# A change to a kernel

A Trainium2 kernel in raw Bass. Each change is traced through the code before it is run; then its result is given, and at the end why.

## The inputs

From the reference program:

~~~python
kernel_name = 'mk_prb_d1_jaxref_r8_a2012c'
_drawn_inputs = setup_inputs
def setup_inputs(seed: int=0):
    np.random.seed(seed)
    _w = jnp.asarray
    def _L0_attn_setup():
        import jax, jax.numpy as jnp
        import numpy as np
        NUM_HEADS = 16
        EPS = 1e-06
        def _phi(x):
            return jax.nn.elu(x) + 1.0
        key = jax.random.key(seed)
        ks = jax.random.split(key, 5)
        B, L, D = (4, 1024, 128)
        scale = 0.02
        return {'x': jax.random.normal(ks[0], (B, L, D), dtype=jnp.float32), 'Wq': jax.random.normal(ks[1], (D, D), dtype=jnp.float32) * scale, 'Wk': jax.random.normal(ks[2], (D, D), dtype=jnp.float32) * scale, 'Wv': jax.random.normal(ks[3], (D, D), dtype=jnp.float32) * scale, 'Wo': jax.random.normal(ks[4], (D, D), dtype=jnp.float32) * scale}
    _L0_attn_in = _L0_attn_setup()
    def _L0_ffn_setup():
        import jax, jax.numpy as jnp
        import numpy as np
        B, S, D, H, O, E, K = (4, 256, 128, 256, 128, 8, 2)
        key = jax.random.key(seed)
        ks = jax.random.split(key, 8)
        x = jax.random.normal(ks[0], (B, S, D), dtype=jnp.float32)
        gate_w = jax.random.uniform(ks[1], (E, D), dtype=jnp.float32, minval=-1, maxval=1) * np.sqrt(6.0 / D)
        gate_b = jnp.zeros((E,), dtype=jnp.float32)
        w1 = jax.random.uniform(ks[2], (E, D, H), dtype=jnp.float32, minval=-1, maxval=1) * np.sqrt(6.0 / D)
        b1 = jnp.zeros((E, H), dtype=jnp.float32)
        w2 = jax.random.uniform(ks[3], (E, H, O), dtype=jnp.float32, minval=-1, maxval=1) * np.sqrt(6.0 / H)
        b2 = jnp.zeros((E, O), dtype=jnp.float32)
        return {'x': x, 'gate_w': gate_w, 'gate_b': gate_b, 'w1': w1, 'b1': b1, 'w2': w2, 'b2': b2}
    _L0_ffn_in = _L0_ffn_setup()
    _d = {'L0_attn_x': _L0_attn_in['x'], 'L0_attn_Wq': _L0_attn_in['Wq'], 'L0_attn_Wk': _L0_attn_in['Wk'], 'L0_attn_Wv': _L0_attn_in['Wv'], 'L0_attn_Wo': _L0_attn_in['Wo'], 'L0_ffn_gate_w': _L0_ffn_in['gate_w'], 'L0_ffn_gate_b': _L0_ffn_in['gate_b'], 'L0_ffn_w1': _L0_ffn_in['w1'], 'L0_ffn_b1': _L0_ffn_in['b1'], 'L0_ffn_w2': _L0_ffn_in['w2'], 'L0_ffn_b2': _L0_ffn_in['b2']}
    _x0 = _d['L0_attn_x']
    _d['L0_attn_x'] = jax.random.normal(jax.random.fold_in(jax.random.key(seed), 1), (8, 256, 128), dtype=_x0.dtype)
    del _x0
    return _d
def setup_inputs(seed=0):
    import zlib
    import numpy as np
    out = dict(_drawn_inputs(seed))
    spreads = {'L0_ffn_gate_b': (0.0, 0.1), 'L0_ffn_b1': (0.0, 0.1), 'L0_ffn_b2': (0.0, 0.1)}
    factors = {'L0_attn_Wq': 8.0, 'L0_attn_Wk': 8.0, 'L0_attn_Wv': 8.0, 'L0_attn_Wo': 8.0}
    for name, (base, spread) in spreads.items():
        noise = np.random.default_rng([zlib.crc32(name.encode()), seed]).standard_normal(out[name].shape)
        drawn = base * np.exp(spread * noise) if base else spread * noise
        out[name] = jnp.asarray(drawn.astype(out[name].dtype))
    for name, factor in factors.items():
        out[name] = (out[name] * factor).astype(out[name].dtype)
    return out
~~~

## The kernel

This version passes the check below. Parts that the changes do not touch are left out, as marked.

~~~python
from contextlib import ExitStack
import numpy as np
import concourse.bass as bass
from concourse import mybir
F32 = mybir.dt.float32
BF16 = mybir.dt.bfloat16
U32 = mybir.dt.uint32
I32 = mybir.dt.int32
ALU = mybir.AluOpType
ACT = mybir.ActivationFunctionType
AX_X = mybir.AxisListType.X
P = 128
HEADS = 16
TOP = 2
LN_EPS = 1e-5
DEN_EPS = 1e-6
BIAS_OF_KEY = 64
PAIRS = [(1, 4), (1, 2), (2, 3), (0, 3), (0, 7), (0, 2), (0, 4), (3, 4), (4, 7), (2, 7), (2, 4), (4, 6), (5, 6), (2, 6),
         (0, 6), (6, 7), (3, 6), (1, 6), (1, 7), (1, 3), (0, 1), (1, 5), (2, 5), (3, 5), (3, 7), (5, 7), (0, 5), (4, 5)]
NP = len(PAIRS)
def visits_bound(tiles):
    meets = [[len({e for c in PAIRS[a:b + 1] for e in c}) for b in range(NP)] for a in range(NP)]
    best = [meets[0][b] for b in range(NP)]
    best = [max(meets[a][b] for a in range(b + 1)) for b in range(NP)]
    bounds = [max(best)]
    for _ in range(tiles - 1):
        best = [max(best[a] + meets[a][b] for a in range(b + 1)) for b in range(NP)]
        bounds.append(max(best))
    return bounds
def pair_key(i, j):
    return (i + BIAS_OF_KEY) * (j + BIAS_OF_KEY)
def shape_constants(D, E, T, row, wrow):
    rows = np.arange(D)
    head = rows // (D // HEADS)
    tile_of, expert_of = rows // E, rows % E
    visits = visits_bound(T)[-1]
    def every(v):
        return np.broadcast_to(np.asarray(v, dtype=np.float32), (D, len(v)))
    tokens = np.arange(T)
    parts = [
        (rows[:, None] < rows[None, :]).astype(np.float32),
        (head[:, None] == head[None, :]).astype(np.float32),
        (head[:, None] == np.arange(HEADS)[None, :]).astype(np.float32),
        every([pair_key(i, j) for i, j in PAIRS]),
        every(np.arange(E) + BIAS_OF_KEY),
        ((tokens // 2)[None, :] * (2 * P) + rows[:, None] * 2 + (tokens % 2)[None, :]).astype(np.float32),
        np.array([[float(e in c) for c in PAIRS] for e in expert_of], dtype=np.float32),
        (tile_of * P)[:, None].astype(np.float32),
        ((tile_of + 1) * P)[:, None].astype(np.float32),
        every(np.arange(visits)),
    ]
    nowhere = [0, (T - 1) * P, (T - 1) * row + D + 1 + E]
    table = np.stack([expert_of * wrow, tile_of * P, tile_of * row + D + 1 + expert_of], axis=1) - np.array(nowhere)
    parts.append(table.astype(np.float32))
    last = np.zeros((D, 1), dtype=np.float32)
    last[0:3, 0] = nowhere
    parts.append(last)
    return np.ascontiguousarray(np.concatenate(parts, axis=1))
def linear_attention_with_pair_sorted_experts(nc, x, ident_in_dram, wkvg, wq, wo, gate_b, w1b, w2, b2_blocks, consts,
                                              sorted_dram, out):
    B, S, D = x.shape
    E = gate_b.shape[0]
    T = B * S // P
    NBLK = T // 4
    BW = 4 * P
    R = S // P
    KV = 2 * D
    KVG = KV + E
    NV = D + HEADS
    H = 2 * D
    KC = H // P
    WROW = H + KC
    ROW = D + 1 + E + 1
    LOADS, AHEAD = 8, 3
    BOUND = visits_bound(T)
    NI = BOUND[-1]
    NH, NHP, NYP, NW = 4, 3, 3, 6
    assert D == P and R == 2 and NBLK == 4 and E == 8 and NP == E * (E - 1) // 2
    assert sorted_dram.shape == (T * P, ROW)
    PARTS = [(0, 2), (2, 4), (4, 8), (8, 12), (12, 16)]
    NORM_DVE = [[0, 1], [], [], [], []]
    NORM_ACT = [[], [2, 3], [4, 5, 6], [8, 9], [12, 13]]
    NORM_POOL = [[], [], [7], [10, 11], [14, 15]]
    EARLY, LATE = slice(0, 8), slice(8, T)
    PAIR_GROUPS = [(0, 8), (8, 12), (12, 16)]
    XGROUPS = [(0, 2), (2, 4), (4, 8), (8, 12), (12, 16)]
    WARM_UPS = 11
    x_view = x.rearrange("b (p r) d -> p b r d", r=R)
    out_view = out.rearrange("b (p r) d -> p b r d", r=R)
    out_rows = out.rearrange("b s d -> (b s) d")
    sorted_view = sorted_dram.rearrange("(s p) c -> p s c", p=P)
    with ExitStack() as ctx:
        def sb(name, shape, dt=F32):
            return ctx.enter_context(nc.sbuf_tensor(name, shape, dt))
        def sem(name):
            return ctx.enter_context(nc.semaphore(name))
        x_tok = sb("x_tok", [P, T, D])
        xrow = sb("xrow", [P, T, ROW])
        xT = sb("xT", [P, T * P])
        ident_t = sb("ident", [P, P])
        cst = sb("cst", list(consts.shape))
        wkvg_f = sb("wkvg_f", [P, KVG])
        wq_f = sb("wq_f", [P, D])
        wo_f = sb("wo_f", [P, D])
        b2_f = sb("b2_f", list(b2_blocks.shape))
        gate_bias = sb("gate_bias", [P, E])
        w2_all = sb("w2_all", [P, E * WROW])
        w1_now = sb("w1_now", [P, NW, WROW])
        ones = sb("ones", [P, P])
        ones_bf = sb("ones_bf", [P, BW], BF16)
        zero_bf = sb("zero_bf", [P, BW], BF16)
# ... lines 112 to 141 left out
        chosen = sb("chosen", [P, T, TOP, E])
        gated = sb("gated", [P, T, TOP, E])
        gates = sb("gates", [P, T, E])
        gatesT = sb("gatesT", [4 * E, NBLK * P])
        start_of = sb("start_of", [P, NP + 1])
        placed = sb("placed", [P, T, NP])
        picked = sb("picked", [P, T, NP])
# ... lines 149 to 152 left out
        visited = sb("visited", [P, 1])
        order = sb("order", [P, 1])
        is_visit = sb("is_visit", [P, NI])
        table = sb("table", [3, NI], I32)
        xs = sb("xs", [P, T * ROW])
        xsT = sb("xsT", [P, T * P])
        token = sb("token", [P, T], U32)
        h = sb("h", [P, NH, KC, P])
        acc = sb("acc", [P, T * D])
        at = np.cumsum([0, P, NV, NP, E, T, NP, 1, 1, NI, 3, 1]).tolist()
        before = cst[:, at[0]:at[1]]
        kv_mask = cst[:, at[1]:at[2]]
        pair_keys = cst[:, at[2]:at[3]]
# ... lines 166 to 169 left out
        tile_to = cst[:, at[7]:at[8]]
        visit_no = cst[:, at[8]:at[9]]
        table_cols = cst[:, at[9]:at[10]]
        nowhere = cst[0:3, at[10]:at[11]]
        assert at[11] == consts.shape[1]
        banks = ctx.enter_context(nc.psum_tensor("banks", [P, 8, 512], F32))
        xT_ps = [banks[:, i % 2, :] for i in range(len(PARTS))]
        q_ps = [banks[:, i, :] for i in (2, 4, 2, 7)]
        vg_four = [banks[:, i:i + 2, 0:R * (D + E)].rearrange("p b (r n) -> p b r n", r=R) for i in (2, 6, 2, 6)]
        k_ps = [banks[:, i, :].rearrange("p (t d) -> p t d", t=4) for i in (4, 1, 0, 5)]
        rank_ps = banks[:, 5, 0:(T + 1) * NP].rearrange("p (t c) -> p t c", c=NP)
        order_ps = banks[:, 6, 0:1]
        table_ps = banks[0:3, 6, P:P + NI]
        kv_ps = [banks[:, i, :] for i in (6, 7, 6, 6)]
        num_ps = [banks[:, 2:4, :] if k % 2 == 0 else banks[:, 0:2, :] for k in range(NBLK)]
        gatesT_ps = banks[0:4 * E, 5, :]
        attT_ps = banks[:, 4, :]
        wo_ps = [banks[:, 5 if k % 2 == 0 else 7, :] for k in range(NBLK)]
        warm_ps = banks[:, 5, 0:P]
        xsT_ps = [banks[:, n % 2, :] for n in range(len(XGROUPS))]
        h_ps = [banks[:, 2 + i, 0:KC * P] for i in range(NHP)]
        y_ps = [banks[:, i, 0:D] for i in (6, 5, 7)]
        x_in = [sem(f"x_in{i}") for i in range(len(PARTS))]
        ident_in = sem("ident_in")
        consts_in = sem("consts_in")
        gate_b_in = sem("gate_b_in")
        b2_in = sem("b2_in")
        wkvg_in = sem("wkvg_in")
        wq_in = sem("wq_in")
        wo_in = sem("wo_in")
        w2_in = sem("w2_in")
        w1_in = [sem(f"w1_in{i}") for i in range(NW)]
        eps_set = sem("eps_set")
        ones_set = sem("ones_set")
        rows_set = sem("rows_set")
# ... lines 205 to 243 left out
        gate_step = sem("gate_step")
        row_dve_done = sem("row_dve_done")
        gates_done = sem("gates_done")
        gates_dve_done = sem("gates_dve_done")
        gatesT_done = sem("gatesT_done")
        gatesT_copied = sem("gatesT_copied")
        table_step = sem("table_step")
        order_done = sem("order_done")
        table_made = sem("table_made")
        table_done = sem("table_done")
        k_done = sem("k_done")
        kexp_done = sem("kexp_done")
# ... lines 256 to 275 left out
        xsT_dve = sem("xsT_dve")
# ... lines 277 to 280 left out
        acc_done = sem("acc_done")
        out_written = sem("out_written")
        block = ctx.enter_context(nc.Block())
        def blk_cols(k):
            return slice(k * BW, (k + 1) * BW)
        def blk_tiles(k):
            return slice(4 * k, 4 * k + 4)
        def part_cols(i):
            return slice(PARTS[i][0] * P, PARTS[i][1] * P)
        def parts_with(t):
            return sum(t >= a for a, _ in PARTS)
        def normalised(i):
            return [sum(len(n) for n in norm[:i + 1]) for norm in (NORM_DVE, NORM_ACT, NORM_POOL)]
        def pairs_known(t):
            return sum(t >= a for a, _ in PAIR_GROUPS)
        def group_of_visit(i):
            return sum(min(i // 2, T - 1) >= a for a, _ in XGROUPS) - 1
        def offsets_of(engine, row, i, top):
            return nc.values_load_multi_w_load_instructions(
                table[row:row + 1, i:min(i + LOADS, NI)], engines=[engine], min_val=0, max_val=top,
                skip_runtime_bounds_check_because="sums of one-hot picks from a table of offsets")[1]
        W_TOP, T_TOP, G_TOP = (E - 1) * WROW, (T - 1) * P, (T - 1) * ROW + D + 1 + E
        @block.sync
        def _(sp):
            def load_x(i):
                a, b = PARTS[i]
                sp.dma_start(x_tok[:, a:b, :].rearrange("p (b r) d -> p b r d", r=R),
                             x_view[:, a // R:b // R]).then_inc(x_in[i], 16)
            for i in range(len(PARTS)):
                load_x(i)
            sp.dma_start(cst[:], consts).then_inc(consts_in, 16)
            sp.dma_start(gate_bias[:], gate_b.partition_broadcast(P)).then_inc(gate_b_in, 16)
            sp.dma_start(wq_f[:], wq).then_inc(wq_in, 16)
            sp.dma_start(wo_f[:], wo).then_inc(wo_in, 16)
            sp.dma_start(b2_f[:], b2_blocks).then_inc(b2_in, 16)
            sp.dma_start(w2_all[:], w2).then_inc(w2_in, 16)
            def store_base(k):
                sp.wait_ge(res_done, k + 1)
                sp.dma_start(out_view[:, 2 * k:2 * k + 2],
                             res[:, blk_tiles(k), :].rearrange("p (b r) d -> p b r d", r=R)).then_inc(base_out, 16)
            def load_rows(n):
                a, b = XGROUPS[n]
                sp.dma_start(xs[:, a * ROW:b * ROW].rearrange("p (s c) -> p s c", c=ROW), sorted_view[:, a:b, :]
                             ).then_inc(xs_in[n], 16)
            def load_w1(i, woff):
                if i >= NW:
                    sp.wait_ge(h_done, KC * (i - NW + 1))
                sp.dma_start(w1_now[:, i % NW, :], w1b[:, bass.ds(woff, WROW)]).then_inc(w1_in[i % NW], 16)
            sp.wait_ge(table_done, 1)
            woffs = offsets_of(mybir.EngineType.SP, 0, 0, W_TOP)
            for i in range(NW):
                load_w1(i, woffs[i])
            sp.wait_ge(dispatched, 16 * T)
            for n in range(len(XGROUPS)):
                load_rows(n)
            for k in range(NBLK):
                store_base(k)
            for i in range(NW, NI):
                if i % LOADS == 0:
                    woffs = offsets_of(mybir.EngineType.SP, 0, i, W_TOP)
                load_w1(i, woffs[i % LOADS])
            sp.wait_ge(out_written, 16 * T)
        @block.gpsimd
        def _(pool):
# ... lines 345 to 358 left out
            def shift():
                pool.wait_ge(top_done, EARLY.stop)
                nc.gpsimd.tensor_tensor(shifted[:, EARLY, :], top8[:, EARLY, :],
                                        top8[:, EARLY, 0:1].to_broadcast([P, 8, 8]), ALU.subtract).then_inc(shift_done, 1)
            def gate_values():
# ... lines 364 to 372 left out
                pool.wait_ge(gated_done, 1)
                nc.gpsimd.tensor_tensor(xrow[:, EARLY, D + 1:D + 1 + E], gated[:, EARLY, 0, :], gated[:, EARLY, 1, :],
                                        ALU.add).then_inc(row_done, 1)
                nc.gpsimd.tensor_tensor(gates[:, EARLY, :], gated[:, EARLY, 0, :], gated[:, EARLY, 1, :],
                                        ALU.add).then_inc(gates_done, 1)
            def fill_rows():
                pool.wait_ge(consts_in, 16)
                nc.gpsimd.tensor_copy(before_bf[:], before).then_inc(before_set, 1)
                nc.gpsimd.tensor_copy(xrow[:, :, D:D + 1], token_no.unsqueeze(2)).then_inc(rows_set, 1)
                nc.gpsimd.memset(xrow[:, :, ROW - 1:ROW], 0.0).then_inc(rows_set, 1)
                nc.gpsimd.memset(start_of[:, 0:1], 0.0).then_inc(start_set, 1)
            def dispatch(t):
                g = t // 4
                by_dve, by_act, by_pool = normalised(parts_with(t) - 1)
                pool.wait_ge(slot_done, 1 if g == 0 else 2)
                if g < 2:
                    pool.wait_ge(row_done, 1)
                else:
                    pool.wait_ge(row_dve_done, 1)
                pool.wait_ge(rows_set, 2)
                pool.wait_ge(xn_done, by_dve)
                pool.wait_ge(xn_act_done, by_act)
                pool.wait_ge(xn_pool_done, by_pool)
                nc.gpsimd.indirect_dma_start(
                    out=sorted_dram, out_offset=bass.IndirectOffsetOnAxis(ap=slot[:, t:t + 1], axis=0),
                    in_=xrow[:, t, :], in_offset=None).then_inc(dispatched, 16)
            def token_numbers(n):
                a, b = XGROUPS[n]
                pool.wait_ge(xs_in[n], 16)
                nc.gpsimd.tensor_copy(token[:, a:b], xs[:].rearrange("p (s c) -> p s c", c=ROW)[:, a:b, D]
                                      ).then_inc(token_done, 1)
            def give_back(s):
                if s == 0:
                    pool.wait_ge(token_done, len(XGROUPS))
                    pool.wait_ge(base_out, 16 * NBLK)
                pool.wait_ge(acc_done, BOUND[s])
                nc.gpsimd.indirect_dma_start(
                    out=out_rows, out_offset=bass.IndirectOffsetOnAxis(ap=token[:, s:s + 1], axis=0),
                    in_=acc[:, s * D:(s + 1) * D], in_offset=None, compute_op=ALU.add).then_inc(out_written, 16)
# ... lines 412 to 420 left out
            nc.gpsimd.memset(acc[:], 0.0).then_inc(acc_set, 1)
            for n in range(len(XGROUPS)):
                token_numbers(n)
            for s in range(T):
                give_back(s)
        @block.scalar
        def _(act):
# ... lines 428 to 431 left out
            def deviation(i):
                ts = slice(*PARTS[i])
                act.wait_ge(meanvar_done, PARTS[i][1])
                nc.scalar.activation(std[:, ts], mean_var[:, ts, 1], ACT.Sqrt, bias=eps[:, 0:1]).then_inc(std_done, 1)
            def exponentials():
                nc.scalar.activation(warm[:, 1:2], eps[:], ACT.Exp).then_inc(warm_done, 1)
# ... lines 438 to 442 left out
            def copy_xT(i):
                act.wait_ge(xT_done, i + 1)
                cols = xT[:, part_cols(i)]
                nc.scalar.copy(cols, xT_ps[i][:, 0:cols.shape[1]]).then_inc(xT_copied, 1)
# ... lines 447 to 453 left out
            def copy_v(b):
                act.wait_ge(logits_done, b // 2 + 1)
                nc.scalar.copy(vext[:, R * b:R * b + R, 0:D], vg_four[b // 2][:, b % 2, :, 0:D]).then_inc(v_done, 1)
            def exp_k(k):
                act.wait_ge(k_done, k + 1)
                nc.scalar.activation(kf[:, blk_tiles(k), :], k_ps[k], ACT.Exp).then_inc(kexp_done, 1)
                nc.scalar.activation(k_relu[:, blk_tiles(k), :], k_ps[k], ACT.Relu).then_inc(kexp_done, 1)
            def exp_q(k):
                act.wait_ge(q_done, k + 1)
                nc.scalar.activation(qf[:, blk_cols(k)], q_ps[k], ACT.Exp).then_inc(qexp_done, 1)
                nc.scalar.activation(q_relu[:, blk_cols(k)], q_ps[k], ACT.Relu).then_inc(qexp_done, 1)
            def copy_attT(k):
                act.wait_ge(attT_done, k + 1)
                nc.scalar.copy(attT[:, blk_cols(k)], attT_ps).then_inc(attT_copied, 1)
            def copy_gatesT():
                act.wait_ge(gatesT_done, 1)
                nc.scalar.copy(gatesT[:], gatesT_ps).then_inc(gatesT_copied, 1)
            def copy_xsT(n):
                a, b = XGROUPS[n]
                act.wait_ge(xsT_done, n + 1)
                nc.scalar.copy(xsT[:, a * P:b * P], xsT_ps[n][:, 0:(b - a) * P]).then_inc(xsT_act, 1)
# ... lines 475 to 510 left out
            copy_attT(0)
            exp_q(2)
            exp_q(3)
            copy_gatesT()
            for k in range(1, NBLK):
                copy_attT(k)
            copy_xsT(0)
# ... lines 518 to 524 left out
        def _(dve):
            def statistics(i, half=None):
                a, b = PARTS[i]
                if half is not None:
                    a, b = a + 2 * half, a + 2 * half + 2
                dve.wait_ge(x_in[i], 16)
                for t in range(a, b):
                    nc.vector.bn_stats(stats[:, t, :], x_tok[:, t, :]).then_inc(stats_done, 1)
                for t in range(a, b):
                    dve.wait_ge(stats_done, t + 1)
                    nc.vector.bn_aggr(mean_var[:, t, :], stats[:, t, :]).then_inc(meanvar_done, 1)
# ... lines 536 to 621 left out
            def keep_table():
                dve.wait_ge(table_made, 1)
                nc.vector.tensor_scalar(table[:], table_ps, nowhere, None, ALU.add).then_inc(table_done, 1)
            def late_shift():
                dve.wait_ge(top_done, T)
                nc.vector.tensor_tensor(shifted[:, LATE, :], top8[:, LATE, :], top8[:, LATE, 0:1].to_broadcast([P, 8, 8]),
                                        ALU.subtract).then_inc(shift_dve_done, 1)
# ... lines 629 to 633 left out
            def late_gates():
# ... lines 635 to 647 left out
                dve.wait_ge(gate_step, 4)
                nc.vector.tensor_tensor(xrow[:, LATE, D + 1:D + 1 + E], gated[:, LATE, 0, :], gated[:, LATE, 1, :], ALU.add
                                        ).then_inc(row_dve_done, 1)
                nc.vector.tensor_tensor(gates[:, LATE, :], gated[:, LATE, 0, :], gated[:, LATE, 1, :], ALU.add
                                        ).then_inc(gates_dve_done, 1)
            def finish_k(k):
                ts = blk_tiles(k)
                dve.wait_ge(kexp_done, 2 * k + 2)
                nc.vector.scalar_tensor_tensor(out=kf[:, ts, :], in0=kf[:, ts, :], scalar=1.0, in1=k_relu[:, ts, :],
                                               op0=ALU.min, op1=ALU.add).then_inc(kf_done, 1)
            def finish_q(k):
                dve.wait_ge(qexp_done, 2 * k + 2)
                nc.vector.scalar_tensor_tensor(out=qf[:, blk_cols(k)], in0=qf[:, blk_cols(k)], scalar=1.0,
                                               in1=q_relu[:, blk_cols(k)], op0=ALU.min, op1=ALU.add).then_inc(qf_done, 1)
# ... lines 662 to 683 left out
            def residual(k):
                dve.wait_ge(wo_done, k + 1)
                nc.vector.tensor_tensor(res[:, blk_tiles(k), :], wo_ps[k].rearrange("p (t d) -> p t d", t=4),
                                        x_tok[:, blk_tiles(k), :], ALU.add).then_inc(res_done, 1)
            def copy_xsT(n):
                a, b = XGROUPS[n]
                dve.wait_ge(xsT_done, n + 1)
                nc.vector.tensor_copy(xsT[:, a * P:b * P], xsT_ps[n][:, 0:(b - a) * P]).then_inc(xsT_dve, 1)
            def accumulate(i, toff, goff):
                dve.wait_ge(l2_done, i + 1)
                mine = acc[:, bass.ds(toff, D)]
                if i:
                    dve.wait_ge(acc_done, i)
                nc.vector.scalar_tensor_tensor(out=mine, in0=y_ps[i % NYP], scalar=xs[:, bass.ds(goff, 1)], in1=mine,
                                               op0=ALU.mult, op1=ALU.add).then_inc(acc_done, 1)
            statistics(0)
            statistics(1)
# ... lines 701 to 754 left out
            residual(1)
            residual(2)
            toffs = {0: offsets_of(mybir.EngineType.DVE, 1, 0, T_TOP)}
            goffs = {0: offsets_of(mybir.EngineType.DVE, 2, 0, G_TOP)}
            residual(3)
            dve.wait_ge(acc_set, 1)
            for i in range(NI):
                if i == 0:
                    copy_xsT(1)
                if i == 4:
                    copy_xsT(3)
                accumulate(i, toffs[i // LOADS][i % LOADS], goffs[i // LOADS][i % LOADS])
                j = i + AHEAD
                if j % LOADS == 0 and j < NI:
                    toffs[j // LOADS] = offsets_of(mybir.EngineType.DVE, 1, j, T_TOP)
                if j % LOADS == 1 and j < NI:
                    goffs[j // LOADS] = offsets_of(mybir.EngineType.DVE, 2, j - 1, G_TOP)
        @block.tensor
        def _(pe):
            def warm_up(times, where=warm_ps):
                pe.wait_ge(ones_set, 1)
                for _ in range(times):
                    last = nc.tensor.matmul(where, ones[:], ones[:], start=True, stop=True)
                last.then_inc(pe_warm, 1)
# ... lines 779 to 830 left out
            def project_q(k):
                if k == 0:
                    pe.wait_ge(wq_in, 16)
                    pe.wait_ge(v_done, 6)
                elif k == 1:
                    pe.wait_ge(kexp_done, 2)
                elif k == 2:
                    pe.wait_ge(att_done, 2)
                else:
                    pe.wait_ge(kvmask_done, 2)
                nc.tensor.matmul(q_ps[k], wq_f[:], xT[:, blk_cols(k)], start=True, stop=True).then_inc(q_done, 1)
            def order_visits():
                pe.wait_ge(table_step, 4)
                pe.wait_ge(kvmask_done, NBLK)
                nc.tensor.matmul(order_ps, before, visited[:], start=True, stop=True).then_inc(order_done, 1)
            def make_table():
                pe.wait_ge(table_step, 6)
                nc.tensor.matmul(table_ps, table_cols, is_visit[:], start=True, stop=True).then_inc(table_made, 1)
            def keys_values(k):
                pe.wait_ge(kf_done, k + 1)
                if k == 0:
                    pe.wait_ge(vext_set, 1)
                    pe.wait_ge(v_done, B)
                elif k >= 2:
                    pe.wait_ge(kvmask_done, 1 if k == 2 else 3)
                for b in range(2):
                    for r in range(2):
                        t = 4 * k + 2 * b + r
                        last = nc.tensor.matmul(kv_ps[k][:, 256 * b:256 * b + NV], kf[:, t, :], vext[:, t, :],
                                                start=(r == 0), stop=(r == 1))
                last.then_inc(kv_done, 1)
            def transpose_gates():
                pe.wait_ge(kexp_done, 2 * NBLK)
                pe.wait_ge(gates_done, 1)
                pe.wait_ge(gates_dve_done, 1)
                for k in range(NBLK):
                    last = nc.tensor.transpose(gatesT_ps[:, k * P:(k + 1) * P],
                                               gates[:, blk_tiles(k), :].rearrange("p t e -> p (t e)"), ident_t[:])
                last.then_inc(gatesT_done, 1)
            def numerator(k):
                pe.wait_ge(kvmask_done, k + 1)
                pe.wait_ge(qf_done, k + 1)
                if k == 1:
                    pe.wait_ge(kexp_done, 6)
                elif k >= 2:
                    pe.wait_ge(att_done, 2 * (k - 1))
                for j in range(4):
                    t = 4 * k + j
                    last = nc.tensor.matmul(num_ps[k][:, j // 2, (j % 2) * NV:(j % 2 + 1) * NV],
                                            qf[:, t * P:(t + 1) * P], kv[:, t // 2, :], start=True, stop=True)
                last.then_inc(num_done, 1)
            def transpose_att(k):
                pe.wait_ge(att_done, 2 * k + 2)
                if k:
                    pe.wait_ge(attT_copied, k)
                else:
                    pe.wait_ge(qexp_done, 4)
                for j in range(4):
                    last = nc.tensor.transpose(attT_ps[:, j * P:(j + 1) * P], att[:, 4 * k + j, :], ident_t[:])
                last.then_inc(attT_done, 1)
            def project_out(k):
                if k == 0:
                    pe.wait_ge(wo_in, 16)
                    pe.wait_ge(b2_in, 16)
                    pe.wait_ge(gatesT_copied, 1)
                elif k == 1:
                    pe.wait_ge(qexp_done, 2 * NBLK)
                elif k >= 2:
                    pe.wait_ge(res_done, k - 1)
                for j in range(4):
                    nc.tensor.matmul(wo_ps[k][:, j * P:(j + 1) * P], gatesT[:, k * P:(k + 1) * P],
                                     b2_f[:, j * P:(j + 1) * P], start=(j == 0), stop=False)
                pe.wait_ge(attT_copied, k + 1)
                for j in range(4):
                    t = 4 * k + j
                    last = nc.tensor.matmul(wo_ps[k][:, j * P:(j + 1) * P], attT[:, t * P:(t + 1) * P], wo_f[:],
                                            start=False, stop=(j == 3))
                last.then_inc(wo_done, 1)
            def transpose_rows(n):
                pe.wait_ge(xs_in[n], 16)
                if n < 2:
                    pe.wait_ge(att_done, 2 * NBLK)
                elif n % 2 == 0:
                    pe.wait_ge(xsT_act, n // 2)
                else:
                    pe.wait_ge(xsT_dve, n // 2)
                a, b = XGROUPS[n]
                for s in range(a, b):
                    last = nc.tensor.transpose(xsT_ps[n][:, (s - a) * P:(s - a + 1) * P], xs[:, s * ROW:s * ROW + D],
                                               ident_t[:])
                last.then_inc(xsT_done, 1)
            def first_product(i, toff):
                n = group_of_visit(i)
                pe.wait_ge(w1_in[i % NW], 16 * (i // NW + 1))
                pe.wait_ge(xsT_act, n // 2 + 1)
                if n:
                    pe.wait_ge(xsT_dve, (n + 1) // 2)
                if i < 2:
                    pe.wait_ge(att_done, 2 * NBLK)
                elif i == 2:
                    pe.wait_ge(attT_copied, NBLK)
                else:
                    pe.wait_ge(h_done, KC * (i - NHP + 1))
                for c in range(KC):
                    last = nc.tensor.matmul(h_ps[i % NHP][:, c * P:(c + 1) * P], w1_now[:, i % NW, c * P:(c + 1) * P],
                                            xsT[:, bass.ds(toff, P)], start=True, stop=True)
                last.then_inc(l1_done, 1)
            def second_product(i, woff):
# ... lines 939 to 941 left out
                elif i < NYP:
                    pe.wait_ge(res_done, NBLK - NYP + 1 + i)
                else:
                    pe.wait_ge(acc_done, i - NYP + 1)
                for c in range(KC):
                    last = nc.tensor.matmul(y_ps[i % NYP], h[:, i % NH, c, :],
                                            w2_all[:, bass.ds(woff + c * D, D)],
# ... lines 949 to 980 left out
            project_q(2)
            keys_values(3)
            project_q(3)
            transpose_gates()
            numerator(2)
            numerator(3)
            transpose_att(1)
# ... lines 988 to 1001 left out
            for i in range(NI + 2):
                if i < NI:
                    if i and i % LOADS == 0:
                        toffs = offsets_of(mybir.EngineType.PE, 1, i, T_TOP)
                    first_product(i, toffs[i % LOADS])
                if i == 1:
                    transpose_rows(2)
                if i == 4:
                    transpose_rows(3)
                if i == 12:
                    transpose_rows(4)
# ... lines 1013 to 1016 left out
def kernel(L0_attn_x, L0_attn_Wq, L0_attn_Wk, L0_attn_Wv, L0_attn_Wo, L0_ffn_gate_w, L0_ffn_gate_b,
# ... lines 1018 to 1020 left out
    x = np.ascontiguousarray(L0_attn_x)
    E, D, H = L0_ffn_w1.shape
    T = x.shape[0] * x.shape[1] // P
    row = D + 1 + E + 1
    w1 = np.asarray(L0_ffn_w1).transpose(1, 0, 2)
    b1 = np.asarray(L0_ffn_b1).reshape(E, H // P, P).transpose(2, 0, 1)
    w2 = np.asarray(L0_ffn_w2).reshape(E, H // P, P, D).transpose(2, 0, 1, 3).reshape(P, E, (H // P) * D)
    row_w = H + H // P
    w2 = np.concatenate([w2, np.zeros((P, E, H // P), dtype=np.float32)], axis=2)
    w1b = np.zeros((P, E, row_w), dtype=np.float32)
    w1b[:, :, 0:H] = w1
    w1b[:, :, H:H + H // P] = b1
    b2_blocks = np.zeros((4, E, 4, D), dtype=np.float32)
    for t in range(4):
        b2_blocks[t, :, t] = np.asarray(L0_ffn_b2)
    arrays = {
        "x": x,
        "ident": np.eye(D, dtype=np.float32),
# ... lines 1039 to 1042 left out
        "gate_b": np.ascontiguousarray(L0_ffn_gate_b),
        "w1b": np.ascontiguousarray(w1b.reshape(P, -1)),
        "w2": np.ascontiguousarray(w2.reshape(P, -1)),
        "b2_blocks": b2_blocks.reshape(4 * E, 4 * D),
        "consts": shape_constants(D, E, T, row, row_w),
    }
    nc = bacc.Bacc("TRN2", target_bir_lowering=False, num_devices=1)
    args = [nc.dram_tensor(f"in_{n}", a.shape, mybir.dt.from_np(a.dtype), kind="ExternalInput").ap()
            for n, a in arrays.items()]
    sorted_dram = nc.dram_tensor("sorted_dram", (T * P, row), F32, kind="Internal").ap()
    out = nc.dram_tensor("out", x.shape, F32, kind="ExternalOutput").ap()
# ... lines 1054 to 1057 left out
~~~

## The check

Each version is built for the chip and then run in the instruction-level simulator with its race detector on. The run must end, and the outputs must be finite and agree with the reference within bounds. A version can fail by a data race, a semaphore race, a deadlock, NaN or inf, wrong values, a read of memory that it has not written, or a refusal by the build. The simulator fills memory that was never written with NaN and refuses most reads of bytes that still belong to an earlier tile. The race detector takes semaphore waits and drains, with what follows from them, as order. Queue order serves between TensorE's matmuls and transposes, except in the row-tile case below; on another engine it does not order a compute instruction's write after an earlier compute instruction's read, whatever the distance. It also counts as data races, when nothing orders them, two engines on one PSUM bank and 32-partition quadrant, reads included; two matmuls from different row tiles of one tiling mode into one bank and quadrant; and two Pool instructions in which different Q7 cores both read or both write the same 16 partitions, the cores being counted from each operand's start partition. A wait on an engine's compute instruction covers its earlier compute instructions. Most reads of SBUF or PSUM bytes last written under another tensor's name are refused, padding included.

## Change 1, to the kernel above

~~~diff
--- before.py
+++ after.py
@@ -29,7 +29,7 @@
     return bounds
 def pair_key(i, j):
     return (i + BIAS_OF_KEY) * (j + BIAS_OF_KEY)
-def shape_constants(D, E, T, row, wrow):
+def shape_constants(D, E, T, wrow):
     rows = np.arange(D)
     head = rows // (D // HEADS)
     tile_of, expert_of = rows // E, rows % E
@@ -49,14 +49,14 @@
         ((tile_of + 1) * P)[:, None].astype(np.float32),
         every(np.arange(visits)),
     ]
-    nowhere = [0, (T - 1) * P, (T - 1) * row + D + 1 + E]
-    table = np.stack([expert_of * wrow, tile_of * P, tile_of * row + D + 1 + expert_of], axis=1) - np.array(nowhere)
+    nowhere = [0, (T - 1) * P]
+    table = np.stack([expert_of * wrow, tile_of * P], axis=1) - np.array(nowhere)
     parts.append(table.astype(np.float32))
     last = np.zeros((D, 1), dtype=np.float32)
-    last[0:3, 0] = nowhere
+    last[0:2, 0] = nowhere
     parts.append(last)
     return np.ascontiguousarray(np.concatenate(parts, axis=1))
-def linear_attention_with_pair_sorted_experts(nc, x, ident_in_dram, wkvg, wq, wo, gate_b, w1b, w2, b2_blocks, consts,
+def linear_attention_with_pair_sorted_experts(nc, x, ident_in_dram, wkvg, wq, wo, gate_b, w1b, w2, consts,
                                               sorted_dram, out):
     B, S, D = x.shape
     E = gate_b.shape[0]
@@ -69,8 +69,9 @@
     NV = D + HEADS
     H = 2 * D
     KC = H // P
-    WROW = H + KC
-    ROW = D + 1 + E + 1
+    WROW = H + D
+    W1ROW = H + KC
+    ROW = D + 1 + E
     LOADS, AHEAD = 8, 3
     BOUND = visits_bound(T)
     NI = BOUND[-1]
@@ -85,6 +86,7 @@
     PAIR_GROUPS = [(0, 8), (8, 12), (12, 16)]
     XGROUPS = [(0, 2), (2, 4), (4, 8), (8, 12), (12, 16)]
     WARM_UPS = 11
+    GATE_TILES, GATE_VISITS, GATE_GROUPS = [4, T], [(0, 8), (8, NI)], [2, len(XGROUPS)]
     x_view = x.rearrange("b (p r) d -> p b r d", r=R)
     out_view = out.rearrange("b (p r) d -> p b r d", r=R)
     out_rows = out.rearrange("b s d -> (b s) d")
@@ -102,10 +104,9 @@
         wkvg_f = sb("wkvg_f", [P, KVG])
         wq_f = sb("wq_f", [P, D])
         wo_f = sb("wo_f", [P, D])
-        b2_f = sb("b2_f", list(b2_blocks.shape))
         gate_bias = sb("gate_bias", [P, E])
         w2_all = sb("w2_all", [P, E * WROW])
-        w1_now = sb("w1_now", [P, NW, WROW])
+        w1_now = sb("w1_now", [P, NW, W1ROW])
         ones = sb("ones", [P, P])
         ones_bf = sb("ones_bf", [P, BW], BF16)
         zero_bf = sb("zero_bf", [P, BW], BF16)
@@ -142,7 +143,9 @@
         chosen = sb("chosen", [P, T, TOP, E])
         gated = sb("gated", [P, T, TOP, E])
         gates = sb("gates", [P, T, E])
-        gatesT = sb("gatesT", [4 * E, NBLK * P])
+        gatesT = sb("gatesT", [P, 2, P])
+        gate_of = sb("gate_of", [P, NI])
+        y = sb("y", [P, 2, D])
         start_of = sb("start_of", [P, NP + 1])
         placed = sb("placed", [P, T, NP])
         picked = sb("picked", [P, T, NP])
@@ -153,13 +156,13 @@
         visited = sb("visited", [P, 1])
         order = sb("order", [P, 1])
         is_visit = sb("is_visit", [P, NI])
-        table = sb("table", [3, NI], I32)
+        table = sb("table", [2, NI], I32)
         xs = sb("xs", [P, T * ROW])
         xsT = sb("xsT", [P, T * P])
         token = sb("token", [P, T], U32)
         h = sb("h", [P, NH, KC, P])
         acc = sb("acc", [P, T * D])
-        at = np.cumsum([0, P, NV, NP, E, T, NP, 1, 1, NI, 3, 1]).tolist()
+        at = np.cumsum([0, P, NV, NP, E, T, NP, 1, 1, NI, 2, 1]).tolist()
         before = cst[:, at[0]:at[1]]
         kv_mask = cst[:, at[1]:at[2]]
         pair_keys = cst[:, at[2]:at[3]]
@@ -170,7 +173,7 @@
         tile_to = cst[:, at[7]:at[8]]
         visit_no = cst[:, at[8]:at[9]]
         table_cols = cst[:, at[9]:at[10]]
-        nowhere = cst[0:3, at[10]:at[11]]
+        nowhere = cst[0:2, at[10]:at[11]]
         assert at[11] == consts.shape[1]
         banks = ctx.enter_context(nc.psum_tensor("banks", [P, 8, 512], F32))
         xT_ps = [banks[:, i % 2, :] for i in range(len(PARTS))]
@@ -179,10 +182,11 @@
         k_ps = [banks[:, i, :].rearrange("p (t d) -> p t d", t=4) for i in (4, 1, 0, 5)]
         rank_ps = banks[:, 5, 0:(T + 1) * NP].rearrange("p (t c) -> p t c", c=NP)
         order_ps = banks[:, 6, 0:1]
-        table_ps = banks[0:3, 6, P:P + NI]
+        table_ps = banks[0:2, 6, P:P + NI]
         kv_ps = [banks[:, i, :] for i in (6, 7, 6, 6)]
         num_ps = [banks[:, 2:4, :] if k % 2 == 0 else banks[:, 0:2, :] for k in range(NBLK)]
-        gatesT_ps = banks[0:4 * E, 5, :]
+        gatesT_ps = banks[:, 1, 0:P]
+        gate_of_ps = banks[:, 1, P:P + NI]
         attT_ps = banks[:, 4, :]
         wo_ps = [banks[:, 5 if k % 2 == 0 else 7, :] for k in range(NBLK)]
         warm_ps = banks[:, 5, 0:P]
@@ -193,7 +197,6 @@
         ident_in = sem("ident_in")
         consts_in = sem("consts_in")
         gate_b_in = sem("gate_b_in")
-        b2_in = sem("b2_in")
         wkvg_in = sem("wkvg_in")
         wq_in = sem("wq_in")
         wo_in = sem("wo_in")
@@ -244,9 +247,11 @@
         gate_step = sem("gate_step")
         row_dve_done = sem("row_dve_done")
         gates_done = sem("gates_done")
-        gates_dve_done = sem("gates_dve_done")
         gatesT_done = sem("gatesT_done")
         gatesT_copied = sem("gatesT_copied")
+        gate_of_done = sem("gate_of_done")
+        gate_of_copied = sem("gate_of_copied")
+        y_done = sem("y_done")
         table_step = sem("table_step")
         order_done = sem("order_done")
         table_made = sem("table_made")
@@ -299,7 +304,7 @@
             return nc.values_load_multi_w_load_instructions(
                 table[row:row + 1, i:min(i + LOADS, NI)], engines=[engine], min_val=0, max_val=top,
                 skip_runtime_bounds_check_because="sums of one-hot picks from a table of offsets")[1]
-        W_TOP, T_TOP, G_TOP = (E - 1) * WROW, (T - 1) * P, (T - 1) * ROW + D + 1 + E
+        W_TOP, T_TOP = (E - 1) * WROW, (T - 1) * P
         @block.sync
         def _(sp):
             def load_x(i):
@@ -312,7 +317,6 @@
             sp.dma_start(gate_bias[:], gate_b.partition_broadcast(P)).then_inc(gate_b_in, 16)
             sp.dma_start(wq_f[:], wq).then_inc(wq_in, 16)
             sp.dma_start(wo_f[:], wo).then_inc(wo_in, 16)
-            sp.dma_start(b2_f[:], b2_blocks).then_inc(b2_in, 16)
             sp.dma_start(w2_all[:], w2).then_inc(w2_in, 16)
             def store_base(k):
                 sp.wait_ge(res_done, k + 1)
@@ -325,7 +329,7 @@
             def load_w1(i, woff):
                 if i >= NW:
                     sp.wait_ge(h_done, KC * (i - NW + 1))
-                sp.dma_start(w1_now[:, i % NW, :], w1b[:, bass.ds(woff, WROW)]).then_inc(w1_in[i % NW], 16)
+                sp.dma_start(w1_now[:, i % NW, :], w1b[:, bass.ds(woff, W1ROW)]).then_inc(w1_in[i % NW], 16)
             sp.wait_ge(table_done, 1)
             woffs = offsets_of(mybir.EngineType.SP, 0, 0, W_TOP)
             for i in range(NW):
@@ -373,13 +377,10 @@
                 pool.wait_ge(gated_done, 1)
                 nc.gpsimd.tensor_tensor(xrow[:, EARLY, D + 1:D + 1 + E], gated[:, EARLY, 0, :], gated[:, EARLY, 1, :],
                                         ALU.add).then_inc(row_done, 1)
-                nc.gpsimd.tensor_tensor(gates[:, EARLY, :], gated[:, EARLY, 0, :], gated[:, EARLY, 1, :],
-                                        ALU.add).then_inc(gates_done, 1)
             def fill_rows():
                 pool.wait_ge(consts_in, 16)
                 nc.gpsimd.tensor_copy(before_bf[:], before).then_inc(before_set, 1)
                 nc.gpsimd.tensor_copy(xrow[:, :, D:D + 1], token_no.unsqueeze(2)).then_inc(rows_set, 1)
-                nc.gpsimd.memset(xrow[:, :, ROW - 1:ROW], 0.0).then_inc(rows_set, 1)
                 nc.gpsimd.memset(start_of[:, 0:1], 0.0).then_inc(start_set, 1)
             def dispatch(t):
                 g = t // 4
@@ -389,7 +390,7 @@
                     pool.wait_ge(row_done, 1)
                 else:
                     pool.wait_ge(row_dve_done, 1)
-                pool.wait_ge(rows_set, 2)
+                pool.wait_ge(rows_set, 1)
                 pool.wait_ge(xn_done, by_dve)
                 pool.wait_ge(xn_act_done, by_act)
                 pool.wait_ge(xn_pool_done, by_pool)
@@ -401,6 +402,13 @@
                 pool.wait_ge(xs_in[n], 16)
                 nc.gpsimd.tensor_copy(token[:, a:b], xs[:].rearrange("p (s c) -> p s c", c=ROW)[:, a:b, D]
                                       ).then_inc(token_done, 1)
+            def take_gates(half):
+                first, end = (0, GATE_TILES[0]) if half == 0 else GATE_TILES
+                if half:
+                    pool.wait_ge(gatesT_done, 1)
+                nc.gpsimd.tensor_copy(gates[:, first:end, :],
+                                      xs[:].rearrange("p (s c) -> p s c", c=ROW)[:, first:end, D + 1:D + 1 + E]
+                                      ).then_inc(gates_done, 1)
             def give_back(s):
                 if s == 0:
                     pool.wait_ge(token_done, len(XGROUPS))
@@ -421,6 +429,8 @@
             nc.gpsimd.memset(acc[:], 0.0).then_inc(acc_set, 1)
             for n in range(len(XGROUPS)):
                 token_numbers(n)
+                if n + 1 in GATE_GROUPS:
+                    take_gates(GATE_GROUPS.index(n + 1))
             for s in range(T):
                 give_back(s)
         @block.scalar
@@ -465,9 +475,6 @@
             def copy_attT(k):
                 act.wait_ge(attT_done, k + 1)
                 nc.scalar.copy(attT[:, blk_cols(k)], attT_ps).then_inc(attT_copied, 1)
-            def copy_gatesT():
-                act.wait_ge(gatesT_done, 1)
-                nc.scalar.copy(gatesT[:], gatesT_ps).then_inc(gatesT_copied, 1)
             def copy_xsT(n):
                 a, b = XGROUPS[n]
                 act.wait_ge(xsT_done, n + 1)
@@ -511,7 +518,6 @@
             copy_attT(0)
             exp_q(2)
             exp_q(3)
-            copy_gatesT()
             for k in range(1, NBLK):
                 copy_attT(k)
             copy_xsT(0)
@@ -648,8 +654,6 @@
                 dve.wait_ge(gate_step, 4)
                 nc.vector.tensor_tensor(xrow[:, LATE, D + 1:D + 1 + E], gated[:, LATE, 0, :], gated[:, LATE, 1, :], ALU.add
                                         ).then_inc(row_dve_done, 1)
-                nc.vector.tensor_tensor(gates[:, LATE, :], gated[:, LATE, 0, :], gated[:, LATE, 1, :], ALU.add
-                                        ).then_inc(gates_dve_done, 1)
             def finish_k(k):
                 ts = blk_tiles(k)
                 dve.wait_ge(kexp_done, 2 * k + 2)
@@ -689,12 +693,27 @@
                 a, b = XGROUPS[n]
                 dve.wait_ge(xsT_done, n + 1)
                 nc.vector.tensor_copy(xsT[:, a * P:b * P], xsT_ps[n][:, 0:(b - a) * P]).then_inc(xsT_dve, 1)
-            def accumulate(i, toff, goff):
+            def keep_gates(half):
+                rows = GATE_TILES[half] * E
+                dve.wait_ge(gatesT_done, half + 1)
+                nc.vector.tensor_copy(gatesT[0:rows, half, :], gatesT_ps[0:rows, :]).then_inc(gatesT_copied, 1)
+            def keep_picked_gates(half):
+                a, b = GATE_VISITS[half]
+                dve.wait_ge(gate_of_done, half + 1)
+                nc.vector.tensor_copy(gate_of[:, a:b], gate_of_ps[:, a:b]).then_inc(gate_of_copied, 1)
+            def take_y(i, woff):
                 dve.wait_ge(l2_done, i + 1)
+                if i >= 2:
+                    dve.wait_ge(acc_done, i - 1)
+                nc.vector.tensor_tensor(y[:, i % 2, :], y_ps[i % NYP], w2_all[:, bass.ds(woff + KC * D, D)], ALU.add
+                                        ).then_inc(y_done, 1)
+            def accumulate(i, toff):
+                dve.wait_ge(y_done, i + 1)
+                dve.wait_ge(gate_of_copied, 1 if i < GATE_VISITS[0][1] else 2)
                 mine = acc[:, bass.ds(toff, D)]
                 if i:
                     dve.wait_ge(acc_done, i)
-                nc.vector.scalar_tensor_tensor(out=mine, in0=y_ps[i % NYP], scalar=xs[:, bass.ds(goff, 1)], in1=mine,
+                nc.vector.scalar_tensor_tensor(out=mine, in0=y[:, i % 2, :], scalar=gate_of[:, i:i + 1], in1=mine,
                                                op0=ALU.mult, op1=ALU.add).then_inc(acc_done, 1)
             statistics(0)
             statistics(1)
@@ -755,20 +774,29 @@
             residual(1)
             residual(2)
             toffs = {0: offsets_of(mybir.EngineType.DVE, 1, 0, T_TOP)}
-            goffs = {0: offsets_of(mybir.EngineType.DVE, 2, 0, G_TOP)}
+            woffs = {0: offsets_of(mybir.EngineType.DVE, 0, 0, W_TOP)}
             residual(3)
             dve.wait_ge(acc_set, 1)
+            dve.wait_ge(w2_in, 16)
+            copy_xsT(1)
+            keep_gates(0)
+            keep_picked_gates(0)
+            take_y(0, woffs[0][0])
             for i in range(NI):
-                if i == 0:
-                    copy_xsT(1)
-                if i == 4:
+                if i == 3:
                     copy_xsT(3)
-                accumulate(i, toffs[i // LOADS][i % LOADS], goffs[i // LOADS][i % LOADS])
+                if i == 5:
+                    keep_gates(1)
+                if i == 6:
+                    keep_picked_gates(1)
+                if i + 1 < NI:
+                    take_y(i + 1, woffs[(i + 1) // LOADS][(i + 1) % LOADS])
+                accumulate(i, toffs[i // LOADS][i % LOADS])
                 j = i + AHEAD
                 if j % LOADS == 0 and j < NI:
                     toffs[j // LOADS] = offsets_of(mybir.EngineType.DVE, 1, j, T_TOP)
-                if j % LOADS == 1 and j < NI:
-                    goffs[j // LOADS] = offsets_of(mybir.EngineType.DVE, 2, j - 1, G_TOP)
+                if j % LOADS == 1 and j - 1 < NI:
+                    woffs[(j - 1) // LOADS] = offsets_of(mybir.EngineType.DVE, 0, j - 1, W_TOP)
         @block.tensor
         def _(pe):
             def warm_up(times, where=warm_ps):
@@ -859,14 +887,18 @@
                         last = nc.tensor.matmul(kv_ps[k][:, 256 * b:256 * b + NV], kf[:, t, :], vext[:, t, :],
                                                 start=(r == 0), stop=(r == 1))
                 last.then_inc(kv_done, 1)
-            def transpose_gates():
-                pe.wait_ge(kexp_done, 2 * NBLK)
-                pe.wait_ge(gates_done, 1)
-                pe.wait_ge(gates_dve_done, 1)
-                for k in range(NBLK):
-                    last = nc.tensor.transpose(gatesT_ps[:, k * P:(k + 1) * P],
-                                               gates[:, blk_tiles(k), :].rearrange("p t e -> p (t e)"), ident_t[:])
-                last.then_inc(gatesT_done, 1)
+            def transpose_gates(half):
+                pe.wait_ge(gates_done, half + 1)
+                tiles = GATE_TILES[half]
+                pe.wait_ge(xsT_dve, half + 1)
+                nc.tensor.transpose(gatesT_ps[0:tiles * E, :], gates[:, 0:tiles, :].rearrange("p t e -> p (t e)"),
+                                    ident_t[:]).then_inc(gatesT_done, 1)
+            def pick_gates(half):
+                pe.wait_ge(gatesT_copied, half + 1)
+                a, b = GATE_VISITS[half]
+                rows = GATE_TILES[half] * E
+                nc.tensor.matmul(gate_of_ps[:, a:b], gatesT[0:rows, half, :], is_visit[0:rows, a:b],
+                                 start=True, stop=True).then_inc(gate_of_done, 1)
             def numerator(k):
                 pe.wait_ge(kvmask_done, k + 1)
                 pe.wait_ge(qf_done, k + 1)
@@ -891,20 +923,16 @@
             def project_out(k):
                 if k == 0:
                     pe.wait_ge(wo_in, 16)
-                    pe.wait_ge(b2_in, 16)
-                    pe.wait_ge(gatesT_copied, 1)
+                    pe.wait_ge(kexp_done, 2 * NBLK)
                 elif k == 1:
                     pe.wait_ge(qexp_done, 2 * NBLK)
                 elif k >= 2:
                     pe.wait_ge(res_done, k - 1)
-                for j in range(4):
-                    nc.tensor.matmul(wo_ps[k][:, j * P:(j + 1) * P], gatesT[:, k * P:(k + 1) * P],
-                                     b2_f[:, j * P:(j + 1) * P], start=(j == 0), stop=False)
                 pe.wait_ge(attT_copied, k + 1)
                 for j in range(4):
                     t = 4 * k + j
                     last = nc.tensor.matmul(wo_ps[k][:, j * P:(j + 1) * P], attT[:, t * P:(t + 1) * P], wo_f[:],
-                                            start=False, stop=(j == 3))
+                                            start=True, stop=True)
                 last.then_inc(wo_done, 1)
             def transpose_rows(n):
                 pe.wait_ge(xs_in[n], 16)
@@ -914,6 +942,7 @@
                     pe.wait_ge(xsT_act, n // 2)
                 else:
                     pe.wait_ge(xsT_dve, n // 2)
+                    pe.wait_ge(gate_of_copied, 1)
                 a, b = XGROUPS[n]
                 for s in range(a, b):
                     last = nc.tensor.transpose(xsT_ps[n][:, (s - a) * P:(s - a + 1) * P], xs[:, s * ROW:s * ROW + D],
@@ -942,7 +971,7 @@
                 elif i < NYP:
                     pe.wait_ge(res_done, NBLK - NYP + 1 + i)
                 else:
-                    pe.wait_ge(acc_done, i - NYP + 1)
+                    pe.wait_ge(y_done, i - NYP + 1)
                 for c in range(KC):
                     last = nc.tensor.matmul(y_ps[i % NYP], h[:, i % NH, c, :],
                                             w2_all[:, bass.ds(woff + c * D, D)],
@@ -981,7 +1010,6 @@
             project_q(2)
             keys_values(3)
             project_q(3)
-            transpose_gates()
             numerator(2)
             numerator(3)
             transpose_att(1)
@@ -1004,8 +1032,16 @@
                     if i and i % LOADS == 0:
                         toffs = offsets_of(mybir.EngineType.PE, 1, i, T_TOP)
                     first_product(i, toffs[i % LOADS])
+                if i == 0:
+                    transpose_gates(0)
                 if i == 1:
                     transpose_rows(2)
+                if i == 2:
+                    pick_gates(0)
+                if i == 6:
+                    transpose_gates(1)
+                if i == 7:
+                    pick_gates(1)
                 if i == 4:
                     transpose_rows(3)
                 if i == 12:
@@ -1021,18 +1057,15 @@
     x = np.ascontiguousarray(L0_attn_x)
     E, D, H = L0_ffn_w1.shape
     T = x.shape[0] * x.shape[1] // P
-    row = D + 1 + E + 1
+    row = D + 1 + E
     w1 = np.asarray(L0_ffn_w1).transpose(1, 0, 2)
     b1 = np.asarray(L0_ffn_b1).reshape(E, H // P, P).transpose(2, 0, 1)
     w2 = np.asarray(L0_ffn_w2).reshape(E, H // P, P, D).transpose(2, 0, 1, 3).reshape(P, E, (H // P) * D)
-    row_w = H + H // P
-    w2 = np.concatenate([w2, np.zeros((P, E, H // P), dtype=np.float32)], axis=2)
+    row_w = H + D
+    w2 = np.concatenate([w2, np.broadcast_to(np.asarray(L0_ffn_b2)[None], (P, E, D))], axis=2)
     w1b = np.zeros((P, E, row_w), dtype=np.float32)
     w1b[:, :, 0:H] = w1
     w1b[:, :, H:H + H // P] = b1
-    b2_blocks = np.zeros((4, E, 4, D), dtype=np.float32)
-    for t in range(4):
-        b2_blocks[t, :, t] = np.asarray(L0_ffn_b2)
     arrays = {
         "x": x,
         "ident": np.eye(D, dtype=np.float32),
@@ -1043,8 +1076,7 @@
         "gate_b": np.ascontiguousarray(L0_ffn_gate_b),
         "w1b": np.ascontiguousarray(w1b.reshape(P, -1)),
         "w2": np.ascontiguousarray(w2.reshape(P, -1)),
-        "b2_blocks": b2_blocks.reshape(4 * E, 4 * D),
-        "consts": shape_constants(D, E, T, row, row_w),
+        "consts": shape_constants(D, E, T, row_w),
     }
     nc = bacc.Bacc("TRN2", target_bir_lowering=False, num_devices=1)
     args = [nc.dram_tensor(f"in_{n}", a.shape, mybir.dt.from_np(a.dtype), kind="ExternalInput").ap()
~~~

### Trace

1. The hunks in order.
   - Constants: `table` and `nowhere` drop from three columns to two. `b2_blocks` goes. `WROW` becomes 384, `W1ROW` 258, `ROW` 137.
   - Names: `GATE_TILES`=[4,16], `GATE_VISITS`=[(0,8),(8,NI)], `GATE_GROUPS`=[2,5].
   - Buffers: `gatesT` [P,2,P], `gate_of` and `y` are added; `b2_f` goes.
   - PSUM: `gatesT_ps` moves to bank 1 columns 0:128, `gate_of_ps` to bank 1 from 128.
   - Semaphores: `b2_in` and `gates_dve_done` go; `gate_of_done`, `gate_of_copied` and `y_done` come.
   - SP: the b2 load goes; `load_w1` moves 258 columns.
   - Pool: early gates and one memset go, `rows_set` is awaited at 1, `take_gates` comes.
   - ACT: `copy_gatesT` goes.
   - DVE: late gates go; `keep_gates`, `keep_picked_gates` and `take_y` come; `accumulate` and the loop change.
   - PE: `transpose_gates` takes a half, `pick_gates` comes, `project_out` loses its b2 products, `transpose_rows` and `second_product` change waits, the loop gains calls at 0, 2, 6, 7.
   - Host: `w2` carries b2 replicated over partitions.

2. Shapes and offsets. `row_w = H + D` is 384 on the host and `WROW` is 384 in the kernel. The largest w1 read is 7*384+258 = 2946 of 3072. The bias read in `take_y` spans 256..384 of an expert's 384 columns, where the host put b2. `table_cols` has 2 columns, so the product has 2 rows, matching `banks[0:2, 6, ...]`. The consts widths add up with the 2. `ROW`=137 on both sides, with token at column 128 and gates at 129:137.

3. Do the picked gates belong to the right visit? `gates[:, 0:4, :]` flattened as (t e) transposes to 32 rows t*8+e, the row numbering of `is_visit` through `tile_of` and `expert_of`. Every sorted tile meets at least two experts, so visits 0..7 lie in tiles 0..3, and half 0 is enough for them. Half 1 uses all 128 rows. `is_visit` was awaited by PE in `make_table` with `table_step` 6. Values hold.

4. Who writes `gates` before its reads? `take_gates(0)` follows `token_numbers(1)`, by which Pool has waited for `xs_in[0]` and `xs_in[1]`, tiles 0..3. `take_gates(1)` follows n=4, covers tiles 4..15, and waits `gatesT_done` 1. The new write does not touch the columns that the first transpose reads. PE waits `gates_done` at half+1. Closed by those waits.

5. Bank 1 sharing. Users in turn:
   - `transpose_rows(1)`, read by `copy_xsT(1)` (`xsT_dve` 1).
   - `transpose_gates(0)`, which waits `xsT_dve` 1; DVE copies to `gatesT`.
   - `pick_gates(0)`, which waits `gatesT_copied` 1; DVE copies to `gate_of`.
   - `transpose_rows(3)`, which waits `gate_of_copied` 1; `copy_xsT(3)` gives `xsT_dve` 2.
   - `transpose_gates(1)`, which waits that 2.
   - `pick_gates(1)`, which waits `gatesT_copied` 2.

   Each PE write waits for the preceding DVE read, so neither a collision nor a lost tile appears. A start flag clears bits of the whole bank, as the Trainium skill's PSUM page says, but no accumulation is open there.

6. `project_out`. Bank 5 was `k_ps[3]`; `pe.wait_ge(kexp_done, 2 * NBLK)` is now in k=0 in place of the one in the removed transpose. Four column blocks each start and stop alone, so cleared bits do no harm. `copy_gatesT` and its waits went together.

7. The `y` ring of two. `take_y(i)` for i>=2 waits `acc_done` i-1, which is `accumulate(i-2)`, the last reader of slot i%2. `y_ps` reuse waits `y_done` i-2, the take of visit i-3. `accumulate` waits `y_done` i+1. Offsets: `woffs[1]` is loaded at DVE trip 6 (j=9), used by `take_y(8)` in trip 7. `toffs[1]` is loaded in trip 5, used in trip 8.

8. Does the interleaving of DVE and PE advance? `first_product(i)` runs in PE trip i, and `range(NI + 2)` makes the second product lag by two, so `second_product(i-2)`. Its call is in left-out lines 1013-1016; those lie after all the printed extras in the loop body. `l2_done` rises once a visit, as `dve.wait_ge(l2_done, i + 1)` in the passing code needs.
   - Before the DVE loop: `keep_gates(0)` needs PE trip 0; `keep_picked_gates(0)` needs `pick_gates(0)` in trip 2, which precedes any second product and waits only for earlier DVE work. `take_y(0)` needs second(0), also trip 2, after it. Advances.
   - DVE trip 0: `take_y(1)` needs PE trip 3. DVE trip 1: `take_y(2)`, PE trip 4, where `transpose_rows(3)` waits for `xsT_dve` 1 and `gate_of_copied` 1, both there. DVE trip 2: `take_y(3)`, PE trip 5, where second(3) needs `y_done` 1. Advances.
   - DVE trip 3: `copy_xsT(3)` comes first, so PE trip 6's `transpose_gates(1)` gets `xsT_dve` 2; then second(4) serves `take_y(4)`. Advances.

9. DVE trip 4. There is no extra in it: `take_y(5)` waits `l2_done` 6, which second(5) gives in PE trip 7. In PE trip 7 the order is `first_product(7)`, then `if i == 7: pick_gates(1)`, then second(5). `pick_gates(1)` begins with `pe.wait_ge(gatesT_copied, half + 1)`, that is 2.
   Who raises `gatesT_copied` to 2? Only `keep_gates(1)`, called by DVE under `if i == 5`, after `take_y(5)` and `accumulate(4)` of trip 4. So DVE waits for second(5), PE's queue stands at `pick_gates(1)` before it, and PE waits for a DVE instruction behind `take_y(5)`. Each engine's stream holds at its wait, so the circle closes on every schedule.

10. Could the lag be something else? A lag of one would put second(5) in trip 6, before the pick, and free the circle. It would then need only `range(NI + 1)`; the two extra trips exist for a lag of two. The move of `copy_xsT(3)` from DVE trip 4 to 3 also fits it: `transpose_gates(1)` stands before second(4) in PE trip 6, and `take_y(4)` is in DVE trip 3. The second product's position after the extras rests on the printed order of the loop body, since the left-out lines come last in it.

11. Weighing. Values, bank 1, the y ring and the removed waits hold on the printed lines. The fault is the wait circle: DVE at `take_y(5)` for `l2_done` 6, PE at `pick_gates(1)` for `gatesT_copied` 2. It does not depend on timing, so the forecast is a hang; the remaining doubt is the unseen call of the second product.

Verdict before the run: it deadlocks (chance of passing: 6 in 100).

### Result

The version deadlocked.

~~~text
DeadlockException: Deadlock detected!
simulate(): machine quiescent with 9 timeline(s) still parked — deadlock:
  Core 0: DVE waits for PE, PE waits for DVE.
  Core 0: DVE is stuck at I-1420 (EventSemaphore, just before kernel.py:708): l2_done (Sem202) is 5 and must be >= 6. PE I-3029 (Matmult, kernel.py:976) would add 1, but comes 5 instructions after I-3015, where PE is stuck; 53 more instructions would add to it.
  Core 0: PE is stuck at I-3015 (Matmult, kernel.py:900): gatesT_copied (Sem164) is 1 and must be >= 2. DVE I-1437 (TensorCopy, kernel.py:699) would add 1, but comes 6 instructions after I-1420, where DVE is stuck.
  Core 0: PL is stuck at I-628 (RegisterMove, just before kernel.py:417): acc_done (Sem203) is 4 and must be >= 8. DVE I-1435 (TensorScalarPtr, kernel.py:716) would add 1, but comes 5 instructions after I-1420, where DVE is stuck; 54 more instructions would add to it.
  Core 0: ACT is stuck at I-820 (EventSemaphore, just before kernel.py:487): l1_done (Sem200) is 8 and must be >= 9. PE I-3056 (Matmult, kernel.py:964) would add 1, but comes 11 instructions after I-3015, where PE is stuck; 50 more instructions would add to it.
  Core 0: SP is stuck at I-163 (RegisterAlu, just before kernel.py:332): h_done (Sem201) is 16 and must be >= 18. ACT I-821 (Activation, kernel.py:487) would add 1, but comes 1 instruction after I-820, where ACT is stuck; 101 more instructions would add to it.
~~~

## Trying a fix

Step 9 names this circle: DVE parks in `take_y(5)` at `l2_done` 5 of 6, PE in `pick_gates(1)` at `gatesT_copied` 1 of 2. The pick has to stand behind `second(5)`; in PE trip 8 it does, and DVE's order stays as written.

~~~diff
--- before.py
+++ after.py
@@ -1041,5 +1041,5 @@
                 if i == 6:
                     transpose_gates(1)
-                if i == 7:
+                if i == 8:
                     pick_gates(1)
                 if i == 4:
~~~

PE now issues second(5) in trip 7, so `take_y(5)`, `accumulate(4)` and `keep_gates(1)` can run before the pick in trip 8 waits for them. `keep_picked_gates(1)` in DVE trip 6 then needs only that pick, and precedes `take_y(7)`, served in PE trip 9. `accumulate(8)` still comes after the copy. Nothing else writes bank 1 by then on the printed lines. The risk is a value fault or race that the hang hid. Chance of passing: 91 in 100.

The patched version passed the check.

The pass confirms that the circle is gone and that no race or wrong value hid behind it; the patched version was not run on a chip. The patch cures the order and gives up no part of the change: only the second pick moves, one PE trip later. "The pick has to stand behind `second(5)`" is too strong: `keep_gates(1)` ahead of `take_y(5)` would serve too. That `second(5)` is in PE trip 7 rested on left-out lines.

## Why change 1 failed

The rule comes from the code: each queue stops at its own unmet wait, so a wait must not stand ahead of the work that its increment depends on. Before the change the gates were transposed and copied ahead of the visit loops, and within the printed loop PE waited only for DVE work that stood ahead of the DVE visit loop or was on earlier visits or on row groups up to the visit's own. The circle does not depend on timing, so a chip would hang as well: the Trainium skill's page on hangs names unsatisfiable semaphore waits as a cause (not run).

The trace in hindsight. The trace's forecast was right, and step 9 decided it, with the pair of waits that the message prints.

Steps 8 to 10 rested on left-out lines for the second product's lag of two, inferred from `range(NI + 2)`. The result bears it out: I-3029 stands behind I-3015. The values in steps 2 and 3, the bank order in step 5 and the `y` ring in step 7 were not fully exercised by the run that hung; the patched version keeps those lines and passes. Step 5's order also holds with the pick in PE trip 8, since `pick_gates(1)` still waits for `gatesT_copied` 2.

To carry over. When two engines' unrolled loops exchange results through new calls placed at fixed trips, list each queue's order for those trips and check that the call that feeds the other engine stands before the wait on anything the other engine issues later.
